# A change to a kernel

A Trainium2 kernel in raw Bass. Each change is traced through the code before it is run; then its result is given, and at the end why.

## The inputs

From the reference program:

~~~python
kernel_name = 'mk_cond_resid_d1_seqx_r2_f48a25'
_drawn_inputs = setup_inputs
def setup_inputs(seed: int=0):
    np.random.seed(seed)
    _w = jnp.asarray
    def _rec_inputs():
        import jax
        import jax.numpy as jnp
        _rk = jax.random.key(seed)
        x = -7.109e-05 + 0.9999 * jax.random.normal(jax.random.fold_in(_rk, 1), (128, 128, 512), jnp.float32)
        _lenS = 128 - jax.random.randint(jax.random.fold_in(_rk, 7), (128,), 0, max(1, 128 // 4) + 1, jnp.int32)
        _lenS2 = 128 - jax.random.randint(jax.random.fold_in(_rk, 8), (128,), 0, max(1, 128 // 4) + 1, jnp.int32)
        itok_B_0_8 = jax.random.randint(jax.random.fold_in(_rk, 11), (128,), 0, 9, jnp.int32)
        return (x, itok_B_0_8)
    x, itok_B_0_8 = _rec_inputs()
    def _L0_cond_setup():
        import jax, jax.numpy as jnp
        import numpy as np
        LN_EPS = 1e-05
        key = jax.random.key(seed)
        ks = jax.random.split(key, 8)
        B, S, H, A, L = (32, 1024, 512, 128, 10)
        return {'hidden_states': jax.random.normal(ks[0], (B, S, H), dtype=jnp.float32), 'language_ids': jax.random.randint(ks[1], (B,), 0, L, dtype=jnp.int64), 'W1': jax.random.normal(ks[2], (L, H, A), dtype=jnp.float32) * (1.0 / np.sqrt(H)), 'b1': jnp.zeros((L, A), dtype=jnp.float32), 'W2': jax.random.normal(ks[3], (L, A, H), dtype=jnp.float32) * (1.0 / np.sqrt(A)), 'b2': jnp.zeros((L, H), dtype=jnp.float32), 'gamma': jnp.ones((L, H), dtype=jnp.float32), 'beta': jnp.zeros((L, H), dtype=jnp.float32)}
    _L0_cond_all = _L0_cond_setup()
    _L0_cond_in = {k: v for k, v in _L0_cond_all.items() if k in ('W1', 'b1', 'W2', 'b2', 'gamma', 'beta')}
    del _L0_cond_all
    return {'x': x, 'itok_B_0_8': itok_B_0_8, 'L0_cond_W1': _L0_cond_in['W1'], 'L0_cond_b1': _L0_cond_in['b1'], 'L0_cond_W2': _L0_cond_in['W2'], 'L0_cond_b2': _L0_cond_in['b2'], 'L0_cond_gamma': _L0_cond_in['gamma'], 'L0_cond_beta': _L0_cond_in['beta']}
def setup_inputs(seed=0):
    import zlib
    import numpy as np
    out = dict(_drawn_inputs(seed))
    spreads = {'L0_cond_b1': (0.0, 0.1),
     'L0_cond_b2': (0.0, 0.1),
     'L0_cond_gamma': (1.0, 0.2),
     'L0_cond_beta': (0.0, 0.1)}
    factors = {}
    for name, (base, spread) in spreads.items():
        noise = np.random.default_rng([zlib.crc32(name.encode()), seed]).standard_normal(out[name].shape)
        drawn = base * np.exp(spread * noise) if base else spread * noise
        out[name] = jnp.asarray(drawn.astype(out[name].dtype))
    for name, factor in factors.items():
        out[name] = (out[name] * factor).astype(out[name].dtype)
    return out
~~~

## The kernel

This version passes the check below.

~~~python
from contextlib import ExitStack
import concourse.bass as bass
from concourse import mybir
F32 = mybir.dt.float32
F32R = mybir.dt.float32r
BF16 = mybir.dt.bfloat16
I32 = mybir.dt.int32
ALU = mybir.AluOpType
ACT = mybir.ActivationFunctionType
LN_EPS = 1e-5
UNROLL = 16
PAIRS = UNROLL // 2
Y_BANKS = 4
LAG = 4
START_LAG = 7
H_SLOTS = 16
H_T_SLOTS = 4
B2_BY_POOL = (1, 5, 9, 13)
B2_LATE = 2
W2_SLOTS = 3
NORM_LAG = 4
def build(nc, x, ids, w1, b1, w2, b2, gamma, beta, out):
    B, S, H = x.shape
    L, _, A = w1.shape
    C = H // 128
    TURNS = B // UNROLL
    W_CHUNKS = 5
    LC = L // W_CHUNKS
    X_AFTER_W2 = (1, 3)
    HIGH_BY_DVE, HIGH_BY_POOL, HIGH_BY_ACT = (0, 2, 3, 4), (1,), ()
    assert S == 128 and A == 128 and H == 512 and B % UNROLL == 0 and TURNS > 2
    x_pairs = x.rearrange("(n b) s h -> s n b h", b=2)
    out_pairs = out.rearrange("(n b) s h -> s n b h", b=2)
    with ExitStack() as ctx:
        def sb(name, shape, dt):
            return ctx.enter_context(nc.sbuf_tensor(name, shape, dt))
        def psum(name, shape, dt):
            return ctx.enter_context(nc.psum_tensor(name, shape, dt))
        def sem(name):
            return ctx.enter_context(nc.semaphore(name))
        w1_all = sb("w1_all", [128, L, C, A], F32)
        w2_stage = sb("w2_stage", [128, W2_SLOTS, LC, H], F32)
        w2_high = sb("w2_high", [128, L, H], F32R)
        w2_low = sb("w2_low", [128, L, H], F32R)
        gamma_all = sb("gamma_all", [128, L, H], F32)
        b2_all = sb("b2_all", [128, L, H], F32)
        x_b2 = sb("x_b2", [128, 2, H], F32)
        beta_all = sb("beta_all", [128, L, H], F32)
        b1_all = sb("b1_all", [128, L], F32)
        rows = sb("rows", [3 * L, H], F32)
        cut = sb("cut", [128, 3, H], BF16)
        parts = sb("parts", [128, H], BF16)
        pick_row = sb("pick_row", [128, 3 * L], BF16)
        pick = sb("pick", [128, 3 * L, 128], BF16)
        identity = sb("identity", [128, 128], F32)
        ids_raw = sb("ids_raw", [1, B], I32)
        ids_fix = sb("ids_fix", [1, 2, B], F32)
        lang_ids = sb("lang_ids", [1, B], I32)
        eps = sb("eps", [128, 1], F32)
        x_io = sb("x_io", [128, UNROLL, H], F32)
        x_T = sb("x_T", [128, 2, C, S], F32)
        h_rows = sb("h_rows", [128, 2, A], F32)
        h_T = sb("h_T", [128, H_T_SLOTS, S], F32)
        h_high = sb("h_high", [128, H_SLOTS, S], F32R)
        h_low = sb("h_low", [128, H_SLOTS, S], F32R)
        squares = cut
        row_sum = sb("row_sum", [128, UNROLL], F32)
        mean = sb("mean", [128, UNROLL], F32)
        sq_sum = sb("sq_sum", [128, UNROLL], F32)
        table_load = sb("table_load", [128, 1], F32)
        std = sb("std", [128, UNROLL], F32)
        rstd = sb("rstd", [128, UNROLL], F32)
        ps_T = [psum(f"ps_T{i}", [128, C, S], F32) for i in range(2)]
        ps_h = psum("ps_h", [128, H], F32)
        ps_hT = psum("ps_hT", [128, H], F32)
        ps_y = [psum(f"ps_y{i}", [128, H], F32) for i in range(Y_BANKS)]
        s_ids = sem("s_ids")
        s_b1 = sem("s_b1")
        s_rows = sem("s_rows")
        s_b2 = sem("s_b2")
        x_b2_ready = sem("x_b2_ready")
        s_w1 = sem("s_w1")
        s_w2 = [sem(f"s_w2_{n}") for n in range(W_CHUNKS)]
        w2_high_ready = [sem(f"w2_high_ready{n}") for n in range(W_CHUNKS)]
        w2_low_ready = sem("w2_low_ready")
        x_loaded = [sem(f"x_loaded{i}") for i in range(PAIRS)]
        ids_step = sem("ids_step")
        ids_ready = sem("ids_ready")
        set_ready = sem("set_ready")
        parts_zero = sem("parts_zero")
        identity_ready = sem("identity_ready")
        pick_step = sem("pick_step")
        pick_ready = sem("pick_ready")
        cut_step = sem("cut_step")
        parts_ready = sem("parts_ready")
        spread = sem("spread")
        spread_act = sem("spread_act")
        spread_dve = sem("spread_dve")
        x_beta_ready = sem("x_beta_ready")
        x_turned = sem("x_turned")
        x_T_ready = sem("x_T_ready")
        h_summed = sem("h_summed")
        h_rows_ready = sem("h_rows_ready")
        h_turned = sem("h_turned")
        h_high_ready = sem("h_high_ready")
        h_T_ready = sem("h_T_ready")
        h_low_ready = sem("h_low_ready")
        adapted = sem("adapted")
        y_ready = sem("y_ready")
        squared = sem("squared")
        scaled = sem("scaled")
        out_ready = sem("out_ready")
        mean_ready = sem("mean_ready")
        std_ready = sem("std_ready")
        rstd_ready = sem("rstd_ready")
        stored = [sem(f"stored{i}") for i in range(PAIRS)]
        block = ctx.enter_context(nc.Block())
        def langs_of(engine, t, n):
            return nc.values_load_multi_w_load_instructions(
                lang_ids[0:1, bass.ds(t, n)], engines=[engine.engine], min_val=0, max_val=L - 1,
                skip_runtime_bounds_check_because="VectorE keeps lang_ids within the tables")[1]
        def seconds_done(j, first, last):
            if j < 0:
                return 0 if first else j - LAG + 1
            if first:
                return max(0, min(j - LAG, (j - START_LAG) * 3 // 2) + 1)
            if last:
                return min(j, j - LAG + 1 + (j + 1) // (UNROLL // (LAG - 1)))
            return j - LAG + 1
        def seconds(j, first, last):
            return range(seconds_done(j - 1, first, last), seconds_done(j, first, last))
        LEFT = B - seconds_done(UNROLL - 1, False, True) - (TURNS - 1) * UNROLL
        LEFT_NORMS = B - seconds_done(UNROLL - 2, False, True) - (TURNS - 1) * UNROLL
        def h_bank(bank, j, early):
            if early and j % 2 == 1:
                bank = ps_y[2 if bank is ps_h else 3]
            return bank[:, 0:128]
        def spread_to(n):
            return (gamma_all if n < L else beta_all)[:, n % L, :]
        def b2_by_pool(j, first):
            return j in B2_BY_POOL[B2_LATE if first else 0:]
        def b2_slot(j):
            return B2_BY_POOL.index(j) % 2
        def b2_count(i, j):
            return i * len(B2_BY_POOL) + B2_BY_POOL.index(j) + 1 - B2_LATE
        def w2_chunk(table, n):
            return table[:, n * LC:(n + 1) * LC, :]
        def of_lang(table, lang):
            return table[:, bass.ds(lang, 1), :].rearrange("p o h -> p (o h)")
        def all_turns(engine, turn):
            turn(0, True, False)
            with engine.Fori(1, TURNS - 1) as i:
                turn(i, False, False)
            turn(TURNS - 1, False, True)
        @block.sync
        def _(sp):
            sp.dma_start(ids_raw[:, :], ids.rearrange("(a b) -> a b", a=1)).then_inc(s_ids, 16)
            for k, table in enumerate((b2, gamma, beta)):
                sp.dma_start(rows[k * L:(k + 1) * L, :], table).then_inc(s_rows, 16)
            def first_x(k):
                sp.dma_start(x_io[:, 2 * k:2 * k + 2, :], x_pairs[:, k, :, :]).then_inc(x_loaded[k], 16)
            def load_w2(n):
                if n >= W2_SLOTS:
                    sp.wait_ge(w2_low_ready, n - W2_SLOTS + 1)
                sp.dma_start(w2_stage[:, n % W2_SLOTS, :, :], w2[n * LC:(n + 1) * LC].rearrange("l a h -> a l h"))\
                    .then_inc(s_w2[n], 16)
            first_x(0)
            for n in range(W_CHUNKS):
                langs = slice(n * LC, (n + 1) * LC)
                sp.dma_start(w1_all[:, langs, :, :], w1[langs].rearrange("l (c p) a -> p l c a", p=128)).then_inc(s_w1, 16)
                if n == 1:
                    sp.wait_ge(parts_zero, 1)
                    for k in range(3):
                        sp.wait_ge(cut_step, 2 * k + 1)
                        sp.dma_start(parts[32 * k:32 * k + 3 * L, :], cut[0:3 * L, k, :]).then_inc(parts_ready, 16)
            first_x(1)
            for n in range(W_CHUNKS):
                load_w2(n)
                if n in X_AFTER_W2:
                    first_x(2 + X_AFTER_W2.index(n))
            for k in range(2 + len(X_AFTER_W2), PAIRS):
                first_x(k)
            sp.dma_start(b2_all[:, :, :], b2.partition_broadcast(128)).then_inc(s_b2, 16)
            def store_pair(i, k):
                sp.wait_ge(out_ready, i * UNROLL + 2 * k + 2)
                sp.dma_start(out_pairs[:, bass.ds(i * PAIRS + k, 1), :, :].rearrange("s o b h -> s (o b) h"),
                             x_io[:, 2 * k:2 * k + 2, :]).then_inc(stored[k], 16)
            def load_pair(i, k):
                sp.wait_ge(stored[k], 16 * i)
                sp.dma_start(x_io[:, 2 * k:2 * k + 2, :],
                             x_pairs[:, bass.ds(i * PAIRS + k, 1), :, :].rearrange("s o b h -> s (o b) h"))\
                    .then_inc(x_loaded[k], 16)
            def turn(i, first, last):
                for k in range(PAIRS):
                    if last and k == PAIRS - 1:
                        for b in range(2):
                            sp.wait_ge(out_ready, B - 1 + b)
                            sp.dma_start(out[B - 2 + b], x_io[:, UNROLL - 2 + b, :]).then_inc(stored[k], 16)
                        continue
                    store_pair(i, k)
                    if k == 0 and not first:
                        load_pair(i, PAIRS - 1)
                    elif k > 0 and not last:
                        load_pair(i + 1, k - 1)
            all_turns(sp, turn)
            for k in range(PAIRS):
                sp.wait_ge(stored[k], 16 * (TURNS + (k == PAIRS - 1)))
        @block.gpsimd
        def _(pool):
            nc.gpsimd.memset(parts[:, :], 0.0).then_inc(parts_zero, 1)
            nc.gpsimd.memset(identity[:, :], 0.0).then_inc(set_ready, 1)
            nc.gpsimd.memset(pick_row[:, :], 0.0).then_inc(set_ready, 1)
            nc.gpsimd.memset(eps[:, :], LN_EPS).then_inc(set_ready, 1)
            pool.wait_ge(set_ready, 3)
            for g in range(3):
                nc.gpsimd.affine_select(out=pick_row[:, :], in_=pick_row[:, :], compare_op=ALU.not_equal, fill=1.0,
                                        base=-32 * g, pattern=[[-1, 3 * L]], channel_multiplier=1).then_inc(pick_step, 1)
                pool.wait_ge(pick_step, g + 1)
            nc.gpsimd.affine_select(out=identity[:, :], in_=identity[:, :], compare_op=ALU.not_equal, fill=1.0,
                                    base=0, pattern=[[-1, 128]], channel_multiplier=1).then_inc(identity_ready, 1)
            def low_h(t, j):
                pool.wait_ge(h_high_ready, t + 1)
                pool.wait_ge(h_T_ready, t + 1)
                nc.gpsimd.tensor_tensor(h_low[:, j % H_SLOTS, :], h_T[:, j % H_T_SLOTS, :],
                                        h_high[:, j % H_SLOTS, :].bitcast(F32), ALU.subtract).then_inc(h_low_ready, 1)
            pool.wait_ge(ids_ready, 1)
            for n in HIGH_BY_POOL:
                pool.wait_ge(s_w2[n], 16)
                nc.gpsimd.tensor_copy(w2_chunk(w2_high, n), w2_stage[:, n % W2_SLOTS, :, :]).then_inc(w2_high_ready[n], 1)
            pool.wait_ge(spread_act, L)
            pool.wait_ge(spread_dve, L)
            def add_beta(t, j, lang):
                pool.wait_ge(y_ready, t + 1)
                nc.gpsimd.tensor_tensor(x_io[:, j, :], x_io[:, j, :], of_lang(beta_all, lang), ALU.add)\
                    .then_inc(x_beta_ready, 1)
            def add_b2(t, j, lang, fresh):
                if not fresh:
                    pool.wait_ge(y_ready, t - 7)
                nc.gpsimd.tensor_tensor(x_b2[:, b2_slot(j), :], x_io[:, j, :], of_lang(b2_all, lang), ALU.add)\
                    .then_inc(x_b2_ready, 1)
            def turn(i, first, last):
                behind = 0 if first else LAG + 1
                langs = langs_of(pool, i * UNROLL - behind, UNROLL - 1 + behind)
                for j in range(UNROLL):
                    t = i * UNROLL + j
                    if not (first and j == 0):
                        low_h(t - 1, (j - 1) % UNROLL)
                    if b2_by_pool(j - 1, first):
                        if first:
                            pool.wait_ge(s_b2, 16)
                        add_b2(t - 1, j - 1, langs[j - 1 + behind], first)
                    for u in seconds(j - 1, first, last):
                        add_beta(i * UNROLL + u, u % UNROLL, langs[u + behind])
            all_turns(pool, turn)
            low_h(B - 1, UNROLL - 1)
            langs = langs_of(pool, B - LEFT_NORMS, LEFT_NORMS)
            for k in range(LEFT_NORMS, 0, -1):
                add_beta(B - k, UNROLL - k, langs[LEFT_NORMS - k])
        @block.scalar
        def _(act):
            act.dma_start(b1_all[:, :], b1.rearrange("l a -> a l"), allow_slow_non_contiguous=True).then_inc(s_b1, 16)
            act.wait_ge(set_ready, 3)
            nc.scalar.activation(table_load[:, :], eps[:, :], ACT.Sqrt, bias=eps[:, 0:1])
            act.wait_ge(pick_step, 3)
            for k in (1, 2, 0):
                nc.scalar.copy(pick[:, k * L:(k + 1) * L, :],
                               pick_row[:, k * L:(k + 1) * L].unsqueeze(2).broadcast_to([128, L, 128])).then_inc(pick_ready, 1)
            act.wait_ge(ids_ready, 1)
            first_langs = langs_of(act, 0, UNROLL - 1)
            for n in range(0, 2 * L, 2):
                act.wait_ge(spread, n + 1)
                nc.scalar.copy(spread_to(n), ps_y[n % Y_BANKS][:, :]).then_inc(spread_act, 1)
            def copy_x_T(t, j, fresh):
                act.wait_ge(x_turned, t + 1)
                if not fresh:
                    act.wait_ge(h_summed, t - 1)
                nc.scalar.copy(x_T[:, j % 2, :, :], ps_T[j % 2][:, :, :]).then_inc(x_T_ready, 1)
            def copy_h(t, j, early):
                act.wait_ge(h_summed, t + 1)
                nc.scalar.copy(h_rows[:, j % 2, :], h_bank(ps_h, j, early)).then_inc(h_rows_ready, 1)
            def relu(t, j, lang, fresh, early):
                act.wait_ge(h_turned, t + 1)
                if not fresh:
                    act.wait_ge(adapted, t - H_SLOTS + 1)
                if not (fresh and j < H_T_SLOTS):
                    act.wait_ge(h_low_ready, t - H_T_SLOTS + 1)
                bias = b1_all[:, bass.ds(lang, 1)]
                nc.scalar.activation(h_high[:, j % H_SLOTS, :], h_bank(ps_hT, j, early), ACT.Relu, bias=bias).then_inc(h_high_ready, 1)
                nc.scalar.activation(h_T[:, j % H_T_SLOTS, :], h_bank(ps_hT, j, early), ACT.Relu, bias=bias).then_inc(h_T_ready, 1)
            def square(t, j):
                act.wait_ge(y_ready, t + 1)
                nc.scalar.activation(squares[:, j % 2, :], ps_y[j % Y_BANKS][:, :], ACT.Square, scale=-float(H),
                                     bias=row_sum[:, j:j + 1], accum_out=sq_sum[:, j:j + 1]).then_inc(squared, 1)
            def root(t, j):
                act.wait_ge(squared, t + 1)
                nc.scalar.activation(std[:, j - 1:j + 1], sq_sum[:, j - 1:j + 1], ACT.Sqrt, scale=float(H) ** -3,
                                     bias=eps[:, 0:1]).then_inc(std_ready, 1)
            def turn(i, first, last):
                behind = 0 if first else 1
                langs = first_langs if first else langs_of(act, i * UNROLL - behind, UNROLL - 1 + behind)
                for j in range(UNROLL):
                    t = i * UNROLL + j
                    early = first and j < START_LAG
                    if not early:
                        relu(t - 1, (j - 1) % UNROLL, langs[j - 1 + behind], first, first and j - 1 < START_LAG)
                    if not (last and j == UNROLL - 1):
                        copy_x_T(t + 1, (j + 1) % UNROLL, first and j < 1)
                    copy_h(t, j, early)
                    if early and j > 0:
                        relu(t - 1, j - 1, langs[j - 1], True, True)
                    if first and j + 1 in HIGH_BY_ACT:
                        high_w2(j + 1)
                    for u in seconds(j - 1, first, last):
                        norm_sums(i * UNROLL + u, u % UNROLL)
            def high_w2(n):
                act.wait_ge(s_w2[n], 16)
                nc.scalar.copy(w2_chunk(w2_high, n), w2_stage[:, n % W2_SLOTS, :, :]).then_inc(w2_high_ready[n], 1)
            def norm_sums(t, j):
                square(t, j)
                if j % 2 == 1:
                    root(t, j)
            act.wait_ge(s_b1, 16)
            copy_x_T(0, 0, True)
            all_turns(act, turn)
            relu(B - 1, UNROLL - 1, langs_of(act, B - 1, 1)[0], False, False)
            for k in range(LEFT_NORMS, 0, -1):
                norm_sums(B - k, UNROLL - k)
        @block.tensor
        def _(pe):
            def turn_x(t, i, j):
                if j % 2 == 0:
                    pe.wait_ge(x_loaded[j // 2], 16 * (i + 1))
                for c in range(C):
                    last = nc.tensor.transpose(ps_T[j % 2][:, c, :], x_io[:, j, c * 128:(c + 1) * 128], identity[:, :])
                last.then_inc(x_turned, 1)
            def first_product(t, j, lang, early):
                pe.wait_ge(x_T_ready, t + 1)
                for c in range(C):
                    last = nc.tensor.matmul(h_bank(ps_h, j, early), x_T[:, j % 2, c, :],
                                            w1_all[:, bass.ds(lang, 1), c, :].rearrange("p o a -> p (o a)"),
                                            start=(c == 0), stop=(c == C - 1))
                last.then_inc(h_summed, 1)
            def turn_h(t, j, early):
                pe.wait_ge(h_rows_ready, t + 1)
                nc.tensor.transpose(h_bank(ps_hT, j, early), h_rows[:, j % 2, :], identity[:, :]).then_inc(h_turned, 1)
            def second_product(t, j, lang, fresh, early):
                h = j % H_SLOTS
                if not fresh:
                    pe.wait_ge(out_ready, t - Y_BANKS + 1)
                bank = ps_y[j % Y_BANKS][:, :]
                with_b2 = not b2_by_pool(j, early)
                if with_b2:
                    nc.tensor.matmul(bank, of_lang(pick, lang), parts[:, :], start=True, stop=False)
                pe.wait_ge(h_high_ready, t + 1)
                nc.tensor.matmul(bank, h_high[:, h, :], of_lang(w2_high, lang), start=not with_b2, stop=False)
                nc.tensor.matmul(bank, h_high[:, h, :], of_lang(w2_low, lang), start=False, stop=False)
                pe.wait_ge(h_low_ready, t + 1)
                nc.tensor.matmul(bank, h_low[:, h, :], of_lang(w2_high, lang), start=False, stop=True)\
                    .then_inc(adapted, 1)
            def turn(i, first, last):
                behind = 0 if first else LAG
                langs = first_langs if first else langs_of(pe, i * UNROLL - behind, UNROLL + behind)
                for j in range(UNROLL):
                    t = i * UNROLL + j
                    early = first and j < START_LAG
                    if not early:
                        turn_h(t - 1, (j - 1) % UNROLL, first and j - 1 < START_LAG)
                    if not (last and j == UNROLL - 1):
                        turn_x(t + 1, i + (j + 1) // UNROLL, (j + 1) % UNROLL)
                    first_product(t, j, langs[j + behind], early)
                    if early and j > 0:
                        turn_h(t - 1, j - 1, True)
                    if first and j == START_LAG:
                        for n in range(W_CHUNKS):
                            pe.wait_ge(w2_high_ready[n], 1)
                        pe.wait_ge(w2_low_ready, W_CHUNKS)
                    for u in seconds(j, first, last):
                        second_product(i * UNROLL + u, u % UNROLL, langs[u + behind], first and u < Y_BANKS, first)
            pe.wait_ge(identity_ready, 1)
            turn_x(0, 0, 0)
            pe.wait_ge(ids_ready, 1)
            first_langs = langs_of(pe, 0, UNROLL)
            pe.wait_ge(parts_ready, 48)
            pe.wait_ge(pick_ready, 1)
            for n in range(2 * L):
                if n == L:
                    pe.wait_ge(pick_ready, 2)
                if n >= Y_BANKS:
                    pe.wait_ge(spread_dve if n % 2 else spread_act, (n - Y_BANKS) // 2 + 1)
                nc.tensor.matmul(ps_y[n % Y_BANKS][:, :], pick[:, L + n, :], parts[:, :], start=True, stop=True)\
                    .then_inc(spread, 1)
            pe.wait_ge(s_w1, 16 * W_CHUNKS)
            pe.wait_ge(spread_act, L)
            pe.wait_ge(spread_dve, L)
            pe.wait_ge(pick_ready, 3)
            all_turns(pe, turn)
            turn_h(B - 1, UNROLL - 1, False)
            langs = langs_of(pe, B - LEFT, LEFT)
            for k in range(LEFT, 0, -1):
                second_product(B - k, UNROLL - k, langs[LEFT - k], False, False)
        @block.vector
        def _(dve):
            dve.wait_ge(s_ids, 16)
            nc.vector.tensor_scalar(ids_fix[:, 0, :], ids_raw[:, :], 0.0, float(L), ALU.is_lt, ALU.mult).then_inc(ids_step, 1)
            dve.wait_ge(ids_step, 1)
            nc.vector.tensor_tensor(ids_fix[:, 1, :], ids_raw[:, :], ids_fix[:, 0, :], ALU.add).then_inc(ids_step, 1)
            dve.wait_ge(ids_step, 2)
            nc.vector.tensor_scalar(lang_ids[:, :], ids_fix[:, 1, :], 0.0, float(L - 1), ALU.max, ALU.min).then_inc(ids_ready, 1)
            dve.wait_ge(s_rows, 3 * 16)
            nc.vector.tensor_copy(cut[0:3 * L, 0, :], rows[:, :]).then_inc(cut_step, 1)
            dve.wait_ge(cut_step, 1)
            nc.vector.tensor_tensor(rows[:, :], rows[:, :], cut[0:3 * L, 0, :], ALU.subtract).then_inc(cut_step, 1)
            dve.wait_ge(cut_step, 2)
            nc.vector.tensor_copy(cut[0:3 * L, 1, :], rows[:, :]).then_inc(cut_step, 1)
            dve.wait_ge(cut_step, 3)
            nc.vector.tensor_tensor(rows[:, :], rows[:, :], cut[0:3 * L, 1, :], ALU.subtract).then_inc(cut_step, 1)
            dve.wait_ge(cut_step, 4)
            nc.vector.tensor_copy(cut[0:3 * L, 2, :], rows[:, :]).then_inc(cut_step, 1)
            for n in range(1, 2 * L, 2):
                dve.wait_ge(spread, n + 1)
                nc.vector.tensor_copy(spread_to(n), ps_y[n % Y_BANKS][:, :]).then_inc(spread_dve, 1)
            dve.wait_ge(spread_act, L)
            dve.wait_ge(spread_dve, L)
            for n in range(W_CHUNKS):
                if n in HIGH_BY_DVE:
                    dve.wait_ge(s_w2[n], 16)
                    nc.vector.tensor_copy(w2_chunk(w2_high, n), w2_stage[:, n % W2_SLOTS, :, :]).then_inc(w2_high_ready[n], 1)
                dve.wait_ge(w2_high_ready[n], 1)
                nc.vector.tensor_tensor(w2_chunk(w2_low, n), w2_stage[:, n % W2_SLOTS, :, :], w2_chunk(w2_high, n).bitcast(F32),
                                        ALU.subtract).then_inc(w2_low_ready, 1)
            dve.wait_ge(ids_ready, 1)
            def add_x(t, i, j, early):
                dve.wait_ge(adapted, t + 1)
                x_rows = x_io[:, j, :]
                if b2_by_pool(j, early):
                    dve.wait_ge(x_b2_ready, b2_count(i, j))
                    x_rows = x_b2[:, b2_slot(j), :]
                bank = ps_y[j % Y_BANKS][:, :]
                nc.vector.scalar_tensor_tensor(bank, bank, 1.0, x_rows, ALU.mult, ALU.add,
                                               accum_out=row_sum[:, j:j + 1]).then_inc(y_ready, 1)
            def means(t, j):
                dve.wait_ge(y_ready, t + 1)
                nc.vector.tensor_scalar(mean[:, j - 1:j + 1], row_sum[:, j - 1:j + 1], 1.0 / H, None, ALU.mult)\
                    .then_inc(mean_ready, 1)
            def invert(q, j):
                dve.wait_ge(std_ready, q + 1)
                nc.vector.reciprocal(rstd[:, j:j + 2], std[:, j:j + 2]).then_inc(rstd_ready, 1)
            def scale(t, q, j, lang):
                if j % 2 == 0:
                    dve.wait_ge(mean_ready, q + 1)
                    dve.wait_ge(squared, t + 2)
                bank = ps_y[j % Y_BANKS][:, :]
                nc.vector.scalar_tensor_tensor(bank, bank, mean[:, j:j + 1], of_lang(gamma_all, lang),
                                               ALU.subtract, ALU.mult).then_inc(scaled, 1)
            def finish(t, q, j):
                if j % 2 == 0:
                    dve.wait_ge(rstd_ready, q + 1)
                dve.wait_ge(scaled, t + 1)
                dve.wait_ge(x_beta_ready, t + 1)
                nc.vector.scalar_tensor_tensor(x_io[:, j, :], ps_y[j % Y_BANKS][:, :], rstd[:, j:j + 1],
                                               x_io[:, j, :], ALU.mult, ALU.add).then_inc(out_ready, 1)
            def step(i, j, langs, has_norm, has_means, has_sum, early=False):
                t = i * UNROLL + j
                late = (j - NORM_LAG) % UNROLL
                q = (i + (j - NORM_LAG) // UNROLL) * PAIRS + late // 2
                if has_norm:
                    if late % 2 == 0:
                        invert(q, late)
                        for b in range(2):
                            scale(t - NORM_LAG, q, late + b, langs[b])
                    finish(t - NORM_LAG, q, late)
                if has_means and j % 2 == 1:
                    means(t - 2, (j - 2) % UNROLL)
                if has_sum:
                    add_x(t - 1, i + (j - 1) // UNROLL, (j - 1) % UNROLL, early)
            def turn(i, first, last):
                behind = 0 if first else NORM_LAG
                langs = langs_of(dve, i * UNROLL - behind, UNROLL - NORM_LAG + behind)
                for j in range(UNROLL):
                    has_norm = not (first and j < NORM_LAG)
                    step(i, j, langs[j - NORM_LAG + behind:] if has_norm else None, has_norm,
                         not (first and j < 2), not (first and j == 0), first)
            all_turns(dve, turn)
            langs = langs_of(dve, B - NORM_LAG, NORM_LAG)
            for j in range(NORM_LAG):
                step(TURNS, j, langs[j:], True, j == 1, j == 0)
INPUTS = ["x", "itok_B_0_8", "L0_cond_W1", "L0_cond_b1", "L0_cond_W2", "L0_cond_b2", "L0_cond_gamma", "L0_cond_beta"]
def kernel(**inputs):
    import numpy as np
    import concourse.bacc as bacc
    from concourse.bass_utils import run_bass_kernel_spmd
    nc = bacc.Bacc("TRN2", target_bir_lowering=False, num_devices=1)
    arrays, args = {}, []
    for name in INPUTS:
        a = np.ascontiguousarray(inputs[name])
        arrays[f"in_{name}"] = a
        args.append(nc.dram_tensor(f"in_{name}", a.shape, mybir.dt.from_np(a.dtype), kind="ExternalInput").ap())
    out = nc.dram_tensor("out", inputs["x"].shape, F32, kind="ExternalOutput").ap()
    build(nc, *args, out)
    return run_bass_kernel_spmd(nc, [arrays], core_ids=[0]).results[0]["out"]
~~~

## The check

Each version is built for the chip and then run in the instruction-level simulator with its race detector on. The run must end, and the outputs must be finite and agree with the reference within bounds. A version can fail by a data race, a semaphore race, a deadlock, NaN or inf, wrong values, a read of memory that it has not written, or a refusal by the build. The simulator fills memory that was never written with NaN and refuses most reads of bytes that still belong to an earlier tile.

## Change 1, to the kernel above

~~~diff
--- before.py
+++ after.py
@@ -11,8 +11,8 @@
 UNROLL = 16
 PAIRS = UNROLL // 2
 Y_BANKS = 4
-LAG = 4
-START_LAG = 7
+LAG = 5
+START_LAG = 6
 H_SLOTS = 16
 H_T_SLOTS = 4
 B2_BY_POOL = (1, 5, 9, 13)
@@ -123,7 +123,7 @@
             if j < 0:
                 return 0 if first else j - LAG + 1
             if first:
-                return max(0, min(j - LAG, (j - START_LAG) * 3 // 2) + 1)
+                return max(0, min(j - LAG, (j - START_LAG) * 6 // 5) + 1)
             if last:
                 return min(j, j - LAG + 1 + (j + 1) // (UNROLL // (LAG - 1)))
             return j - LAG + 1
~~~

### Trace

1. Diff, in order.
- `LAG` 4→5: moves `seconds_done`, `behind` on PE (5) and Pool (6), `LEFT`, `LEFT_NORMS`, the last-turn divisor; it touches use of `ps_y`, `adapted`, `y_ready`, `x_beta_ready`.
- `START_LAG` 7→6: `h_bank` borrowing of `ps_y[2]`, `ps_y[3]`, the ACT/PE order swap, and the W2 waits.
- Factor `* 3 // 2` → `* 6 // 5`: first-turn schedule of second products.

2. First turn. `max(0, min(j-5, (j-6)*6//5)+1)` gives 0 for j≤5, then 1,2,3,4,5 for j=6..10, 7 at 11, 8 at 12, 9, 10, 11 at 15. So PE issues u=0,1,2,3,4 at j=6..10, u=5 and 6 at 11, u=7 at 12, u=10 at 15. No repeats. Turn 1 starts at `seconds_done(-1)` = -5, which is token 11. Continuous.

3. Last turn. Divisor 16//4=4: `min(j, j-4+(j+1)//4)`: -4,-3,-2,0,1,2,3,5,...,10 at j=11, 13 at 14, 15 at 15. `LEFT`=1; `LEFT_NORMS`=16-13=3. ACT and Pool handled `seconds(14)`, up to u=12, so tails 13, 14, 15 fit. PE tail is 15. Counts of `adapted`, `squared`, `x_beta_ready` all reach B.

4. Language indices. PE: u minimum -5, `langs[u + behind]`=0, length 21, maximum 15+5=20. Pool: at j=0, `seconds(-1)`=range(-6,-5), index 0; `langs[j-1+behind]` maximum 19, length 21. ACT loads by j only; DVE uses `NORM_LAG`. In bounds. PE and Pool each hold one more loaded value than before (20→21); the register limit is not in the printed lines, a small remaining build risk.

5. Does a borrowed bank collide with a second product? Early tokens are 0..5; odd token 5 is last in `ps_y[2]` (h) and `ps_y[3]` (hT). At j=6 `turn_h(5, early=True)` writes `ps_y[3]` after `h_rows_ready` 6, so `copy_h(5)` has left `ps_y[2]`. u=2 writes `ps_y[2]` at j=8: closed. u=3 writes `ps_y[3]` at j=9, its pick matmul preceding `h_high_ready`. Reader `relu(5)` is at ACT j=6, before `copy_h(6)`; PE at j=7 waits `h_rows_ready` 7. The Trainium skill on PSUM calls the ScalarE queue strict FIFO, and the increment comes from the later activation's completion. Closed by that wait.

6. Do flags agree at the switch? `first_product(6)` and `copy_h(6)` use early=False, `ps_h`; `relu(5)` passes `5 < START_LAG` true, matching `turn_h(5)`. Token 6 uses `ps_hT` at PE j=7; its old reader `relu(4)` precedes `copy_h(6)`. At j=6 ACT wants `h_turned` 6, which PE issues first in its j=6, needing only `copy_h(5)` from j=5. No cycle.

7. W2. The wait block stands at `j == START_LAG`, 6, ahead of u=0. It needs `w2_low_ready` 5. DVE does those chunks before its turns; SP's `load_w2(3)` and `load_w2(4)` wait on DVE only. `turn_x(7)` needs pair 3, issued by SP after `load_w2(3)`. Closed.

8. Deadlock over four banks. `second_product(u)` waits `out_ready` u-3, so finish(u-4), which for even u needs `squared` of u-3. Steady: ACT does that in slot u+3, requiring PE slot u+3; PE is at u+5. Pool's beta for u-4 is in slot u+2. First turn: u=6 at slot 11 needs square(3), ACT slot 10; u=8 at slot 13 needs square(5), slot 12. Last turn: u=14 at slot 15 needs square(11), ACT slot 13, and beta(10), Pool slot 12; u=4 at slot 7 needs square(1), slot 6. DVE does finish(u-4) before `add_x(u-1)`, so it does not need u itself. All progress.

9. b2 choice. PE's early flag covers tokens 0..10; DVE's covers 0..14. They differ only for tokens 11..14, where `b2_by_pool` gives 13 true and others false either way. Tokens 1 and 5 are still in PE's first turn. Slot reuse: token 17 waits `y_ready` 10, token 9 consumed. Agreement.

10. Rings. `relu(T)` waits `adapted` T-15, PE slot T-11, ahead of ACT slot T+1. `h_T` with 4 slots waits `h_low_ready` T-3; Pool reaches low_h(T-4) in slot T-3, its previous betas at T-10. `x_io`: PE's pair k-1 of the next turn is needed at slot 2k+13, while token 2k+1 finishes around slot 8+2k. No cycle.

11. Weighing: no data fault or cycle appears. The riskiest access is the pick matmul of token 3 into `ps_y[3]` after `relu(5)`; `pe.wait_ge(h_rows_ready, t + 1)` in `turn_h(6)` closes it. The forecast is a pass, with slight doubt over register count.

Verdict before the run: it passes the check (chance of passing: 93 in 100).

### Result

The version passed the check.

## Why change 1 passed

A near version deadlocked:

~~~text
DeadlockException: Deadlock detected!
simulate(): machine quiescent with 10 timeline(s) still parked — deadlock:
  Core 0: DVE waits for PE, PE waits for DVE.
  The program has branches, so an instruction said to be still to come may never run.
  Core 0: DVE is stuck at I-4958 (TensorScalarPtr, kernel.py:439): adapted (Sem146) is 10 and must be >= 11. PE I-2987 (Matmult, kernel.py:358) would add 1, but comes 7 instructions after I-5946, where PE is stuck; 35 more instructions would add to it.
[cut]
~~~

From that version to this one:

~~~diff
--- before.py
+++ after.py
@@ -12,6 +12,6 @@
 PAIRS = UNROLL // 2
 Y_BANKS = 4
-LAG = 4
-START_LAG = 7
+LAG = 5
+START_LAG = 6
 H_SLOTS = 16
 H_T_SLOTS = 4
~~~

The easiest place to break is the handover from the first unrolled turn to the loop. The first turn ends at `max(0, min(j - LAG, (j - START_LAG) * 6 // 5) + 1)`. Turn 1 always starts at `j - LAG + 1` for j = -1, whatever the first turn reached. The rule, from the code, is that at j = 15 the ramp must reach `j - LAG`.

Here (15-6)*6//5 = 10 and 15-5 = 10. So 11 tokens are done and turn 1 starts at 16-5 = 11, with nothing skipped. It holds with no margin.

In the near version, LAG 4 and START_LAG 7 give (15-7)*6//5 = 9 against 11, so only 10 tokens are done. Turn 1 starts at token 12, and tokens 10 and 11 get no second product. The message agrees: `adapted` is 10 and DVE needs 11, which is `add_x` of token 10.

The line where PE is stuck is cut. It is likely `pe.wait_ge(out_ready, t - Y_BANKS + 1)` for token 12, which needs 9, while DVE has finished only tokens 0..7 before that `add_x`. The passing kernel before the change had (15-7)*3//2 = 12, so the minimum was 11 and 12 tokens were done, meeting token 12.

On a chip. No chip run of this version is shown, and a pass in the simulator leaves that open.

The trace in hindsight. The forecast was right. Step 2 decided it: it computed 11 tokens done and turn 1 starting at token 11, the property the near version lacks.

Step 8 is false in two numbers. "square(11), ACT slot 13": in the last turn `seconds_done` is 11 at j=12 and 12 at j=13, so PE issues token 11 at slot 13 and ACT squares it in slot 14. "beta(10), Pool slot 12": PE issues token 10 at slot 12, so Pool adds beta in slot 13. Both still precede PE's slot 15, so the closure holds.

Step 11 ranks the borrowed `ps_y[3]` as riskiest, though the zero-margin handover was tighter. The pass settles step 4's doubt about registers: 21 values each on PE and Pool build.

To carry over. When a change retunes the ramp of a software pipeline whose prologue and loop compute their progress by separate formulas, compare the prologue's count at its last step with the loop's first index, and redo that for every combination of the lag constants and the ramp factor.
